# A change to a kernel

A Trainium2 kernel in raw Bass. Each change is traced through the code before it is run; then its result is given, and at the end why.

## The inputs

From the reference program:

~~~python
kernel_name = 'mk_adaln_d1_jaxref_r8_2cc42c'
~~~

The reference program's inputs, by name, type and shape:

~~~text
L0_attn_x: float32 [4, 512, 128]
L0_attn_Wq: float32 [128, 128]
L0_attn_bq: float32 [128]
L0_attn_Wk: float32 [128, 128]
L0_attn_bk: float32 [128]
L0_attn_Wv: float32 [128, 128]
L0_attn_bv: float32 [128]
L0_attn_Wo: float32 [128, 128]
L0_attn_bo: float32 [128]
L0_ffn_Wm: float32 [128, 128]
L0_ffn_bm: float32 [128]
L0_ffn_expert_emb: float32 [16, 16]
L0_ffn_W1: float32 [16, 16, 64]
L0_ffn_b1: float32 [16, 64]
L0_ffn_W2: float32 [16, 64, 16]
L0_ffn_b2: float32 [16, 16]
L0_ffn_Wo: float32 [128, 128]
L0_ffn_bo: float32 [128]
L0_c: float32 [4, 128]
L0_wmod: float32 [128, 768]
~~~

## The kernel

This version passes the check below. Parts that the changes do not touch are left out, as marked.

~~~python
from contextlib import ExitStack
import numpy as np
import concourse.bass as bass
from concourse import mybir
ALU = mybir.AluOpType
ACT = mybir.ActivationFunctionType
AX = mybir.AxisListType
BF16 = mybir.dt.bfloat16
F32 = mybir.dt.float32
P = 128
NB, T, D = 4, 512, 128
TT = T // P
NH, HS = 16, 8
NR = HS // 2
NP = NH // 2
BLK = 64
NS = T // BLK
NG = 2
GP = NP // NG
VW = P // GP
FH, FD, NE, FI = 8, 16, 16, 64
NEP = NE // 2
HR = 32
EPS = 1e-5
SCALE = float(np.float32(1.0) / np.sqrt(np.float32(HS)))
MASKED = -1e30
TAKEN = -3e38
BF16_ONES = float(np.array([0x3F803F80], np.uint32).view(np.float32)[0])
PARTS_L = (0, 0, 0, 1, 1, 2)
PARTS_R = (0, 1, 2, 0, 1, 0)
NC = len(PARTS_L)
SHIFT = 6
TROWS = NC * FD + 3
def columns(*widths):
    out, at = {}, 0
    for name, w in widths:
        out[name] = (at, at + w)
        at += w
    return out, at
A_COLS, A_W = columns(("we", P), ("wd", P), ("wv", D), ("cos", T), ("sin", T), ("be", 1), ("bd", 1),
                      ("cT", NB), ("wmod", 6 * D), ("bv", D))
B_COLS, B_W = columns(("woT", D), ("bout", D), ("wm", D), ("bm", 1), ("emb", D), ("w2", NEP * HR),
                      ("b2", 2), ("wof", 2 * D), ("bof", D), ("sum", HR), ("first", NE), ("keep", 2))
LN_LINKS, ROPE_LINKS, SHIFT_LINKS, NORM_LINKS, SPLIT_LINKS, ROUTE_LINKS = 7, 4, 4, 2, 3, 14
MAX_UNITS = [(s, k, n) for s in reversed(range(NS))
             for n in [min(GP, T // (BLK * (s + 1)))] for k in range(0, GP, n)]
SCORE_UNITS = [(s, 2 * k, 2, 1) for s in range(4) for k in range(2)] + [
    (4, 0, GP, 2), (5, 0, GP, 2), (6, 0, GP, GP), (7, 0, GP, GP)]
NU = len(SCORE_UNITS)
TURN_AT, ROUTE_AT = 16, 20
EARLY = 4
STEPS = [(hp, half) for hp in range(FH // 2) for half in range(2)]
EH = NEP // 2
UNITS = NG * NU + len(STEPS) * EH
RING = 8
CONSUMED = NG * NS + 2 * len(STEPS)
GMS = 2 * FH
HALVES = 2 * len(STEPS)
MAXIMA = [[("max", g, u) for u in range(len(MAX_UNITS))] for g in range(NG)]
MAXIMA = MAXIMA[0] + MAXIMA[1][:6] + [("mT", 0)] + MAXIMA[1][6:] + [("mT", 1)]
CHUNKS = {}
# ... lines 62 to 65 left out
PREPARE = ["xT", "ue", "uo"]
MISC = {"first": PREPARE + ["v0", "v1"] + MAXIMA,
# ... lines 68 to 72 left out
MISC_N = len(MISC["loop"])
MISC_START = {"first": 0, "second": len(MISC["first"]), "loop": len(MISC["first"]) + len(MISC["second"])}
# ... lines 75 to 77 left out
SOFT, EXPERT = NG * NU, len(STEPS) * EH
CONSUMER = {"softmax": [u // NU * NS + SCORE_UNITS[u % NU][0] for u in range(SOFT)],
            "experts": [2 * (u // EH) + 1 for u in range(EXPERT)]}
GROUPS = {"softmax": NG * NS, "experts": 2 * len(STEPS)}
assert SOFT % RING == 0 and EXPERT % RING == 0
def softmax_at(m, turn=None):
    if turn is None and m == 0:
        return 0, 0, None
    b = m - 1 if turn is None else turn
    return UNITS * b + SOFT, CONSUMED * b + GROUPS["softmax"], "experts"
def experts_at(b, last=False):
    if last:
        return UNITS * b + SOFT, CONSUMED * b + GROUPS["softmax"], "experts"
    return UNITS * b + 2 * SOFT, CONSUMED * b + 2 * GROUPS["softmax"], "softmax"
def weighted(n):
    hp, half = STEPS[n // 2]
    return 2 * hp + n % 2, half
Q_BLOCKS = [[(c, 0) for c in range(4)], [(c, 0) for c in range(4, NC)] + [(c, 1) for c in range(NC)]]
STACKED = {"k_dense": 16 * NC, "q_block0": 16 * len(Q_BLOCKS[0]), "q_block1": 16 * len(Q_BLOCKS[1]), "q_dense": 16 * NC, "k_block": 32 * NC}
CREDIT = {
    "misc_read": 2, "ring_read": 2, "nm_ready": NG,
    "k_dense_stacked": STACKED["k_dense"], "q_block0_stacked": 0, "q_block1_stacked": STACKED["q_block1"], "q_dense_stacked": STACKED["q_dense"],
    "k_block_stacked": 0, "shift_stacked0": 96,
    "shift_stacked1": 96, "t_stacked": 16 * NC, "gm_ready0": GMS // 2, "gm_ready1": GMS // 2, "biased": GMS // 2, "stored": 16,
}
def build(nc, x, pack_a, pack_b, w1_rows, shift_ones, out):
    with ExitStack() as ctx:
        def sb(name, shape, dt=F32):
            return ctx.enter_context(nc.sbuf_tensor(name, shape, dt))
        big = ctx.enter_context(nc.psum_tensor("big", [P, 4, T], F32))
        misc = ctx.enter_context(nc.psum_tensor("misc", [P, 2, T], F32))
        acc = ctx.enter_context(nc.psum_tensor("acc", [P, 2, T], F32))
        ca = sb("ca", [P, A_W])
        cb = sb("cb", [P, B_W])
        A = {k: ca[:, a:b] for k, (a, b) in A_COLS.items()}
        B = {k: cb[:, a:b] for k, (a, b) in B_COLS.items()}
        w2 = B["w2"].rearrange("p (e c) -> p e c", e=NEP)
        wof = B["wof"].rearrange("p (k c) -> p k c", k=2)
        xs = sb("xs", [P, NB, TT, D])
        ident = sb("ident", [P, P])
        tabled = sb("tabled", [P, 1])
        marked = sb("marked", [P, 1])
        minus_half = sb("minus_half", [P, TT])
        identb = sb("identb", [P, P], BF16)
        later_key = sb("later_key", [P, BLK], BF16)
        earlier_query = sb("earlier_query", [P, BLK], BF16)
        sil = sb("sil", [P, 3, NB])
        mod = sb("mod", [P, 6, NB])
        modb = sb("modb", [P, 2, 6])
        gate = sb("gate", [P, 2, NB, D])
        wog = sb("wog", [P, D])
        bog = sb("bog", [P, D])
        wofg = sb("wofg", [P, 2, D])
        bofg = sb("bofg", [P, D])
        stats = sb("stats", [P, 2, TT, 6])
        mean = sb("mean", [P, 2, TT])
# ... lines 134 to 141 left out
        qk = [sb(f"qk{j}", [P, T], BF16) for j in range(3)]
        q_dense = sb("q_dense", [P, NP, T], BF16)
        k_dense = sb("k_dense", [P, NP, T], BF16)
        qk_turned = [sb(f"qk_turned{j}", [P, BLK, NS], BF16) for j in range(3)]
        q_block = sb("q_block", [P, NP, 2, BLK * NS], BF16)
        k_block = sb("k_block", [P, NP, 2, BLK * NS], BF16)
        vals = sb("vals", [P, NP, NS, VW])
        mx = sb("mx", [P, NG, GP, NS])
        nm = sb("nm", [GP * NS, NG, 3, P], BF16)
        nmr = sb("nmr", [GP * NS, P])
        ring = sb("ring", [P, RING, 2 * T])
        osb = sb("osb", [P, T])
# ... lines 154 to 172 left out
        combT = sb("combT", [P, 2, T])
        sums = [osb, yT]
        biased = [osb[:, :], yT[:, :]]
        hT2 = rot
        osum = lg[:, :, :].rearrange("p (t h) e -> p t (h e)", t=TT)
        gsign = gm[:, 0, :].rearrange("p (b d) -> p b d", b=NB)
        gabs = [gm[:, 1 + k, :].rearrange("p (b d) -> p b d", b=NB) for k in range(2)]
        silb = gm[:, 3, :].rearrange("p (b d) -> p b d", b=NB)
        w1f = gm[:, 4:6, :].rearrange("p a t -> p (a t)")
        w1p = gm[:, 6, :].bitcast(BF16)
        s = {n: ctx.enter_context(nc.semaphore(n)) for n in (
            "a_loaded", "b_loaded", "x0_loaded", "x_loaded", "w1_loaded", "ones_loaded",
            "zeroed", "cleared", "marks", "tabled", "shapes_ready", "exp_ready", "abs_ready", "sil_ready", "mod_ready",
            "gates_filled", "setup_link", "modb_ready", "w1_ready",
            "var_ready", "pow_ready", "xn_ready", "out_gates", "expert_gates", "xb_ready", "x1b_ready",
            "misc_filled", "misc_read", "ring_filled", "ring_read", "consumed", "acc_read",
            "qk_ready", "qk_turned", "k_dense_stacked", "q_block0_stacked", "q_block1_stacked", "q_dense_stacked", "k_block_stacked", "nm_ready",
            "shift_stacked0", "shift_stacked1", "tp_ready", "t_stacked", "ex_ready", "w_ready",
            "gm_ready0", "gm_ready1", "biased", "stored", "ln_link", "rope_link", "shift_link", "norm_link", "split_link",
            "route_link")}
        w_spread = [ctx.enter_context(nc.semaphore(f"w_spread{k}")) for k in range(GMS)]
        shift_stacked = [s["shift_stacked0"], s["shift_stacked1"]]
        def use_of(here, name):
            return MISC_START[here[0]] + MISC[here[0]].index(name)
        def bank(here, name):
            return misc[:, use_of(here, name) % 2, :]
        def wait_bank_free(eng, here, name):
            eng.wait_ge(s["misc_read"], here[1] * MISC_N + use_of(here, name) + 1)
        def wait_filled(eng, here, name):
            eng.wait_ge(s["misc_filled"], here[1] * MISC_N + use_of(here, name) + 1)
        def wait_read(eng, here, name):
            eng.wait_ge(s["misc_read"], here[1] * MISC_N + use_of(here, name) + 1 + CREDIT["misc_read"])
        def wait_stacked(eng, stack, b):
            name = f"{stack}_stacked"
            if isinstance(b, int) and b * STACKED[stack] + CREDIT[name] == 0:
                return
            eng.wait_ge(s[name], b * STACKED[stack] + CREDIT[name])
        def wait_consumed(eng, phase, c):
            eng.wait_ge(s["consumed"], phase[1] + c + 1)
        def wait_slot_free(eng, kind, phase, u):
            if u >= RING:
                wait_consumed(eng, phase, CONSUMER[kind][u - RING])
            elif phase[2]:
                wait_consumed(eng, phase, CONSUMER[phase[2]][u - RING] - GROUPS[phase[2]])
        def wait_softmax_over(eng, m, turn=None):
            if turn is not None:
                wait_consumed(eng, softmax_at(None, turn), GROUPS["softmax"] - 1)
            elif m:
                wait_consumed(eng, softmax_at(m - 1), GROUPS["softmax"] - 1)
        def block_diagonal(eng, dst, c, a, j, at, stack):
            r = SHIFT + 2 * NR * c + NR * a
            turned = qk_turned[j][at + 32 * a:at + 32 * a + 32, :, :].rearrange("r q s -> r (q s)")
            eng.dma_start(dst[r:r + NR, :, a, :], turned).then_inc(s[f"{stack}_stacked"], 16)
        def wait_weighted(eng, b, n):
            eng.wait_ge(s[f"gm_ready{n % 2}"], b * (GMS // 2) + n // 2 + 1 + GMS // 2)
        def wait_taken(eng, b, n):
            if n % 2:
                eng.wait_ge(s["biased"], b * (GMS // 2) + n // 2 + 1 + GMS // 2)
            else:
                wait_weighted(eng, b, n)
        block = ctx.enter_context(nc.Block())
        @block.sync
        def _(sp):
# ... lines 236 to 242 left out
            for n in ("k_dense_stacked", "q_block1_stacked", "q_dense_stacked", "shift_stacked0", "shift_stacked1", "t_stacked", "stored"):
                sp.sem_inc(s[n], CREDIT[n])
            sp.wait_ge(s["zeroed"], 1)
            sp.dma_start(k_block[0:SHIFT].rearrange("r p a t -> r (p a t)").bitcast(F32), shift_ones).then_inc(s["ones_loaded"], 16)
            def wait_part(link, per, before, b, j):
                if j < 2:
                    sp.wait_ge(s[link], b * per + before + 2 * j + 1)
                else:
                    sp.wait_ge(s["qk_ready" if link == "rope_link" else "tp_ready"], b + 1)
            def dense(dst, parts, at, done, b=None):
                last = -1
                for c, j in sorted(enumerate(parts), key=lambda x: x[1]):
                    if b is not None and j != last:
                        wait_part("rope_link", ROPE_LINKS, 1, b, j)
                        last = j
                    r = SHIFT + 2 * NR * c
                    sp.dma_start(dst[r:r + 2 * NR, :, :], qk[j][at:at + 64, :]).then_inc(s[done], 16)
            def stack_k(b):
                dense(k_dense, PARTS_R, 64, "k_dense_stacked", b)
            def stack_q_block(b):
                sp.wait_ge(s["qk_turned"], 3 * b + 3)
                for c, a in Q_BLOCKS[1]:
                    block_diagonal(sp, q_block, c, a, PARTS_L[c], 0, "q_block1")
            def stack_q(b, turn=None):
                wait_softmax_over(sp, b, turn)
                dense(q_dense, PARTS_L, 0, "q_dense_stacked")
            def stack_shift(b):
                for g in range(NG):
                    sp.wait_ge(s["nm_ready"], b * NG + g + 1 + CREDIT["nm_ready"])
                    for a in range(2):
                        for j in range(3):
                            r = 3 * a + j
                            sp.dma_start(q_dense[r:r + 1, GP * g:GP * g + GP, :],
                                         nm[:, g, j, BLK * a:BLK * a + BLK]).then_inc(shift_stacked[g], 16)
            def stack_tokens(b):
                last = -1
                for c, j in enumerate(PARTS_L):
                    if j != last:
                        wait_part("split_link", SPLIT_LINKS, 0, b, j)
                        last = j
                    sp.dma_start(tstack[FD * c:FD * c + FD, :, :], tp[j][:, :]).then_inc(s["t_stacked"], 16)
            def spread_weights(here):
                wait_read(sp, here, "wT")
                for n in range(GMS):
                    h, half = weighted(n)
                    r = 32 * (h // 2) + 2 * (h % 2) + half
                    src = wT[r:r + 29:4, :].unsqueeze(1).to_broadcast([NE // 2, FD, T])
                    sp.dma_start(gm[:, n, :], src).then_inc(w_spread[n], 16)
            def store(here):
                wait_read(sp, here, "fo")
                ov = out.rearrange("b (t p) d -> b p t d", p=P)
                sp.dma_start(ov[here[1]], osum).then_inc(s["stored"], 16)
            sp.wait_ge(s["cleared"], 2)
            stack_k(0)
            sp.wait_ge(s["zeroed"], 2)
            stack_q_block(0)
            stack_q(0)
# ... lines 300 to 308 left out
                stack_q_block(b + 2)
                spread_weights(here)
                stack_q(b + 2, b)
                stack_shift(b + 2)
                store(here)
            for here in (("late", NB - 2), ("last", NB - 1)):
                stack_tokens(here[1])
                spread_weights(here)
                store(here)
            sp.wait_ge(s["stored"], 16 * NB + CREDIT["stored"])
        @block.gpsimd
        def _(pool):
            for t in (later_key, earlier_query, ident, identb):
                pool.memset(t[:, :], 0.0)
            pool.memset(minus_half[:, :], -0.5).then_inc(s["shapes_ready"], 1)
            pool.wait_ge(s["shapes_ready"], 1)
            for t in (ident, identb):
                pool.affine_select(out=t[:, :], in_=t[:, :], compare_op=ALU.not_equal, fill=1.0, base=0,
                                   pattern=[[-1, P]], channel_multiplier=1).then_inc(s["shapes_ready"], 1)
            for h in range(2):
                rows = slice(BLK * h, BLK * h + BLK)
                pool.wait_ge(s["shapes_ready"], 3 + 2 * h)
                pool.affine_select(out=later_key[rows], in_=later_key[rows], compare_op=ALU.is_ge, fill=MASKED,
                                   base=0, pattern=[[-1, BLK]], channel_multiplier=1).then_inc(s["shapes_ready"], 1)
                pool.affine_select(out=earlier_query[rows], in_=earlier_query[rows], compare_op=ALU.is_ge,
                                   fill=MASKED, base=0, pattern=[[1, BLK]],
                                   channel_multiplier=-1).then_inc(s["shapes_ready"], 1)
            pool.wait_ge(s["shapes_ready"], 7)
            pool.memset(k_block[:].rearrange("r p a t -> r (p a t)").bitcast(F32), 0.0).then_inc(s["zeroed"], 1)
            pool.memset(q_block[:].rearrange("r p a t -> r (p a t)").bitcast(F32), 0.0).then_inc(s["zeroed"], 1)
            pool.wait_ge(s["zeroed"], 2)
            def mark():
                pool.tensor_tensor(marked[:, 0:1], minus_half[:, 0:1], minus_half[:, 1:2], ALU.add)\
                    .then_inc(s["marks"], 1)
            def stack_q(b):
                if not isinstance(b, int):
                    pool.wait_ge(s["marks"], 2 * b)
                pool.wait_ge(s["qk_turned"], 3 * b + 3)
                mark()
                for c, a in Q_BLOCKS[0]:
                    block_diagonal(pool, q_block, c, a, PARTS_L[c], 0, "q_block0")
            K_BLOCKS = [(c, a, j) for c, j in enumerate(PARTS_R) for a in range(2)]
            def stack_k(b, turn=None):
                pool.wait_ge(s["marks"], 2 * b + 1)
                wait_softmax_over(pool, b, turn)
                mark()
            def k_blocks(blocks):
                for c, a, j in blocks:
                    block_diagonal(pool, k_block, c, a, j, 64, "k_block")
            def rsqrt(n, norm):
                pool.wait_ge(s["var_ready"], n + 1)
                pool.tensor_tensor(rpow[:, norm, :], var[:, norm, :], minus_half[:, :], ALU.pow).then_inc(s["pow_ready"], 1)
            def fold_out(b, here=None):
                if here:
                    wait_read(pool, here, "ao")
                ready = s["out_gates"]
                pool.tensor_tensor(wog[:, :], B["woT"], gate[:, 0, b, :], ALU.mult).then_inc(ready, 1)
                pool.tensor_tensor(bog[:, :], B["bout"], gate[:, 0, b, :], ALU.mult).then_inc(ready, 1)
                pool.wait_ge(ready, 2 * b + 2)
                pool.tensor_tensor(xb[:, :, :], xs[:, b, :, :],
                                   bog[:, :].unsqueeze(1).to_broadcast([P, TT, D]), ALU.add).then_inc(s["xb_ready"], 1)
            def fold_experts(here):
                b = here[1]
                pool.wait_ge(s["misc_read"], b * MISC_N + MISC_START[here[0]] + CREDIT["misc_read"])
                ready = s["expert_gates"]
                pool.tensor_tensor(bofg[:, :], B["bof"], gate[:, 1, b, :], ALU.mult).then_inc(ready, 1)
                for k in range(2):
                    pool.tensor_tensor(wofg[:, k, :], wof[:, k, :], gate[:, 1, b, :], ALU.mult).then_inc(ready, 1)
            def add_bias(here):
                b = here[1]
                wait_read(pool, here, "ao")
                pool.wait_ge(s["expert_gates"], 3 * b + 1)
                pool.tensor_tensor(x1b[:, :, :], x1[:, :, :],
                                   bofg[:, :].unsqueeze(1).to_broadcast([P, TT, D]), ALU.add).then_inc(s["x1b_ready"], 1)
            def experts_out(b, blocks=()):
                blocks = list(blocks)
                for n in range(1, GMS, 2):
                    pool.wait_ge(w_spread[n], 16 * b + 32)
                    pool.wait_ge(s["gm_ready1"], b * (GMS // 2) + n // 2 + GMS // 2)
                    wait_taken(pool, b, n)
                    pool.tensor_tensor(gm[:, n, :], biased[n // 2 % 2], gm[:, n, :], ALU.mult).then_inc(s["gm_ready1"], 1)
                    k_blocks(blocks[:2])
                    del blocks[:2]
# ... lines 392 to 419 left out
            fold_out(NB - 1, here)
            add_bias(here)
            experts_out(NB - 2)
            here = ("last", NB - 1)
            fold_experts(here)
            rsqrt(2 * NB - 1, 1)
            add_bias(here)
            experts_out(NB - 1)
        @block.scalar
        def _(act):
            act.sem_inc(s["ring_read"], CREDIT["ring_read"])
            act.sem_inc(s["biased"], CREDIT["biased"])
            act.wait_ge(s["a_loaded"], 16)
            act.activation(sil[:, 0, :], A["cT"], ACT.Exp, scale=-1.0).then_inc(s["exp_ready"], 1)
            act.wait_ge(s["gates_filled"], 1)
            for k in range(2):
                act.activation(gabs[k], big[:, 1 + k, :].rearrange("p (b d) -> p b d", b=NB), ACT.Abs)\
                   .then_inc(s["abs_ready"], 1)
            def transform(kind, phase, u, src, dst, func, scale):
                act.wait_ge(s["ring_filled"], phase[0] + u + 1)
                wait_slot_free(act, kind, phase, u)
                act.activation(dst, src, func, scale=scale).then_inc(s["ring_read"], 1)
            def turn(b):
                for stack in ("q_block0", "q_block1", "k_block"):
                    wait_stacked(act, stack, b)
                act.wait_ge(s["qk_ready"], b + 1)
                for j in range(3):
                    act.copy(qk_turned[j][:, :, :],
                             qk[j][:, :].rearrange("r (s q) -> r q s", q=BLK)).then_inc(s["qk_turned"], 1)
            def softmax(phase, between):
                for u in range(SOFT):
                    if u in between:
                        between[u]()
                    blk, _, n, per = SCORE_UNITS[u % NU]
                    w = per * (T - BLK * blk)
                    src = big[:, 2 * (u % 2):2 * (u % 2) + n // per, 0:w]
                    dst = ring[:, u % RING, 0:w * (n // per)].rearrange("p (k w) -> p k w", w=w)
                    transform("softmax", phase, u, src, dst, ACT.Exp, SCALE)
            def take_sums(phase):
                for g in range(NG):
                    wait_consumed(act, phase, NS * g + NS - 1)
                    act.copy(sums[g][:, :], acc[:, g, :]).then_inc(s["acc_read"], 1)
            def route(here):
                wait_read(act, here, "lg")
                act.activation(ex[:, :, :], lg[:, :, :], ACT.Exp).then_inc(s["ex_ready"], 1)
            def load_table(func):
                act.activation(tabled[:, 0:1], minus_half[:, 0:1], func).then_inc(s["tabled"], 1)
            def add_bias(b, phase, n):
                _, half = weighted(n)
                wait_consumed(act, phase, n)
                wait_weighted(act, b, n - 4)
                act.activation(biased[n // 2 % 2], acc[:, 1, :], ACT.Identity,
                               bias=B["b2"][:, half:half + 1]).then_inc(s["biased"], 1)
            def experts(b, phase):
                act.wait_ge(s["tabled"], 2 * b + 1)
                load_table(ACT.Gelu)
                for u in range(EXPERT):
                    src = big[:, 2 * (u % 2):2 * (u % 2) + 2, :]
                    dst = ring[:, u % RING, :].rearrange("p (k w) -> p k w", k=2)
                    transform("experts", phase, u, src, dst, ACT.Gelu, 1.0)
                    n = u // 2 - 2
                    if u % 2 and n > 0 and n % 2:
                        add_bias(b, phase, n)
                add_bias(b, phase, GMS - 1)
                act.wait_ge(s["tabled"], 2 * b + 2)
                load_table(ACT.Exp)
            act.wait_ge(s["shapes_ready"], 1)
            load_table(ACT.Exp)
            turn(0)
            softmax(softmax_at(0), {TURN_AT: lambda: turn(1)})
            take_sums(softmax_at(0))
            for b in range(NB - 2):
                softmax(softmax_at(None, b), {TURN_AT: lambda: turn(b + 2), ROUTE_AT: lambda: route(("loop", b))})
                take_sums(softmax_at(None, b))
                experts(b, experts_at(b))
            softmax(softmax_at(NB - 1), {ROUTE_AT: lambda: route(("late", NB - 2))})
            take_sums(softmax_at(NB - 1))
            experts(NB - 2, experts_at(NB - 2))
            route(("last", NB - 1))
            experts(NB - 1, experts_at(NB - 1, last=True))
        @block.vector
        def _(dve):
            for n in ("misc_read", "nm_ready", "gm_ready0"):
                dve.sem_inc(s[n], CREDIT[n])
            def links(name, per, b, part=0, parts=1):
                done = [part * (per // parts)]
                def link(ins):
                    done[0] += 1
                    assert done[0] <= (part + 1) * (per // parts)
                    ins.then_inc(s[name], 1)
                    dve.wait_ge(s[name], b * per + done[0])
                return link
            link = links("setup_link", 100, 0)
            for t in (k_dense, q_dense):
                dve.memset(t[:].rearrange("r p t -> r (p t)").bitcast(F32), 0.0).then_inc(s["cleared"], 1)
            link(dve.memset(vals[:].rearrange("q p s w -> q (p s w)"), 0.0))
            dve.wait_ge(s["exp_ready"], 1)
            link(dve.tensor_scalar(sil[:, 1, :], sil[:, 0, :], 1.0, None, ALU.add))
            link(dve.reciprocal(sil[:, 0, :], sil[:, 1, :]))
            link(dve.tensor_tensor(sil[:, 2, :], sil[:, 0, :], A["cT"], ALU.mult))
            dve.tensor_copy(silb, sil[:, 2, :].unsqueeze(2).to_broadcast([P, NB, P])).then_inc(s["sil_ready"], 1)
            dve.wait_ge(s["mod_ready"], 1)
            link(dve.tensor_copy(mod[:].rearrange("p k b -> p (k b)"), big[:, 0, 0:6 * NB]))
            for k in (1, 4):
                link(dve.tensor_scalar(mod[:, k, :], mod[:, k, :], 1.0, None, ALU.add))
            for a in range(2):
                link(dve.memset(vals[BLK * a:BLK * a + BLK, :, :, (HS + 1) * a + HS:(HS + 1) * a + HS + 1], 1.0))
            def fold_gates():
                dve.wait_ge(s["abs_ready"], 2)
                for k in range(2):
                    raw = big[:, 1 + k, :].rearrange("p (b d) -> p b d", b=NB)
                    link(dve.tensor_scalar(gsign, raw, 0.0, 2.0, ALU.is_ge, ALU.mult))
                    link(dve.tensor_scalar(gabs[k], gabs[k], 0.25, None, ALU.max))
                    link(dve.scalar_tensor_tensor(out=gate[:, k, :, :].rearrange("p b d -> p (b d)"),
                                                  in0=gm[:, 0, :], scalar=-1.0, in1=gm[:, 1 + k, :],
                                                  op0=ALU.add, op1=ALU.mult))
                dve.sem_inc(s["gates_filled"], 1)
            def cut_weights():
                link(dve.memset(tstack[96:P].rearrange("r h t -> r (h t)").bitcast(F32),
                                BF16_ONES))
                dve.wait_ge(s["b_loaded"], 16)
                dve.wait_ge(s["w1_loaded"], 16)
                less1, less2 = B["keep"][:, 0:1], B["keep"][:, 1:2]
                link(dve.tensor_copy(w1p, w1f))
                link(dve.scalar_tensor_tensor(out=w1f, in0=w1p, scalar=less1, in1=w1f, op0=ALU.mult, op1=ALU.add))
                link(dve.tensor_copy(w1p, w1f))
                link(dve.scalar_tensor_tensor(out=w1s[:, :], in0=w1p, scalar=less2, in1=w1f, op0=ALU.mult, op1=ALU.add))
                dve.sem_inc(s["w1_ready"], 1)
# ... lines 548 to 562 left out
            def normalise(src, n, norm, link):
# ... lines 564 to 573 left out
                ins.then_inc(s["xn_ready"], 1)
            def modulate(norm, dst, here, unit, n):
                scale, shift = modb[:, norm, 3 * norm + 1:3 * norm + 2], modb[:, norm, 3 * norm:3 * norm + 1]
                dve.wait_ge(s["modb_ready"], n + 1)
                wait_filled(dve, here, unit)
                dve.tensor_scalar(dst[:, :], bank(here, unit), scale, shift, ALU.mult, ALU.add).then_inc(s["misc_read"], 1)
            def cut(src, parts, link, done):
                link(dve.tensor_copy(parts[0][:, :], src))
                link(dve.tensor_tensor(rest[:, :], src, parts[0][:, :], ALU.subtract))
                link(dve.tensor_copy(parts[1][:, :], rest[:, :]))
                dve.tensor_tensor(parts[2][:, :], rest[:, :], parts[1][:, :], ALU.subtract).then_inc(s[done], 1)
            def rotate(here, b):
# ... lines 586 to 596 left out
                cut(rot[:, :], qk, link, "qk_ready")
            def values(here, b, turn=None):
                wait_softmax_over(dve, b, turn)
                for k in range(2):
                    unit = f"v{k}"
                    wait_filled(dve, here, unit)
                    src = bank(here, unit).rearrange("q (s p a d) -> q s p a d", s=4, p=NP, a=2)
                    bv = A["bv"].rearrange("q (p a d) -> q p a d", p=NP, a=2)
                    for a in range(2):
                        h = slice(BLK * a, BLK * a + BLK)
                        dst = vals[h, :, 4 * k:4 * k + 4, (HS + 1) * a:(HS + 1) * a + HS]
                        ins = dve.tensor_tensor(
                            dst.rearrange("q p s d -> q s p d"), src[h, :, :, a, :],
                            bv[h, :, a, :].unsqueeze(1).to_broadcast([BLK, 4, NP, HS]), ALU.add)
                    ins.then_inc(s["misc_read"], 1)
            def maximum(here, g, u):
                blk, k, n = MAX_UNITS[u]
                w = BLK * (blk + 1)
                unit = ("max", g, u)
                wait_filled(dve, here, unit)
                src = bank(here, unit)[:, 0:n * w].rearrange("p (n w) -> p n w", w=w)
                dve.tensor_reduce(mx[:, g, k:k + n, blk], src, AX.X, ALU.max).then_inc(s["misc_read"], 1)
            def maxima(here, b, uses):
                for use in uses:
                    if use[0] == "max":
                        maximum(here, *use[1:])
                    else:
                        shift(here, b, use[1])
# ... lines 625 to 636 left out
            def divide(here, m, g):
                link = links("norm_link", NORM_LINKS, m, g, NG)
                unit = ("oT", g)
                wait_filled(dve, here, unit)
                rows = bank(here, unit).rearrange("p (k c) -> p k c", c=VW)[:, :, 0:2 * (HS + 1)]
                rows = rows.rearrange("p k (a d) -> p k a d", a=2)
                link(dve.reciprocal(rden[:, g], rows[:, :, :, HS]))
                dve.tensor_tensor(y[:, :, g], rows[:, :, :, 0:HS].rearrange("p (t k) a d -> p t k a d", k=GP),
                                  rden[:, g].rearrange("p (t k) a -> p t k a", k=GP).unsqueeze(4)
                                  .to_broadcast([P, TT, GP, 2, HS]),
                                  ALU.mult).then_inc(s["misc_read"], 1)
            def turn_output(here):
                wait_filled(dve, here, "yT")
                dve.tensor_copy(yT[:, :], bank(here, "yT")).then_inc(s["misc_read"], 1)
            def residual(here):
                dve.wait_ge(s["xb_ready"], here[1] + 1)
                wait_filled(dve, here, "ao")
                dve.tensor_tensor(x1[:].rearrange("p t d -> p (t d)"), bank(here, "ao"),
                                  xb[:].rearrange("p t d -> p (t d)"), ALU.add).then_inc(s["misc_read"], 1)
                wait_read(dve, here, "ao")
            def tokens(here):
                b = here[1]
                link = links("split_link", SPLIT_LINKS, b)
                wait_filled(dve, here, "tT")
                dve.tensor_scalar(tf[:, :], bank(here, "tT"), B["bm"], None, ALU.add).then_inc(s["misc_read"], 1)
                wait_read(dve, here, "tT")
                dve.wait_ge(s["t_stacked"], 16 * NC * b + CREDIT["t_stacked"])
                cut(tf[:, :], tp, link, "tp_ready")
# ... lines 665 to 668 left out
                def wide(t):
                    return t[:, :].unsqueeze(2).to_broadcast([P, n, NE])
# ... lines 671 to 699 left out
            def take_weights(here):
                wait_filled(dve, here, "wT")
                for k in range(GMS):
                    dve.wait_ge(w_spread[k], 16 * here[1] + 16)
                dve.tensor_copy(wT[:, :], bank(here, "wT")).then_inc(s["misc_read"], 1)
            def comb(here, k):
                wait_filled(dve, here, f"cb{k}")
                dve.tensor_copy(combT[:, k, :], bank(here, f"cb{k}")).then_inc(s["misc_read"], 1)
            def experts_out(here, phase, ahead=False):
                b = here[1]
                for n in range(GMS):
# ... lines 711 to 791 left out
            experts_out(here, experts_at(NB - 1, last=True))
        @block.tensor
        def _(pe):
            def matmul(dst, lhsT, rhs, start=True, stop=True):
                return pe.matmul(dst, lhsT, rhs, start=start, stop=stop)
            pe.wait_ge(s["a_loaded"], 16)
            pe.wait_ge(s["sil_ready"], 1)
            for k in range(6):
                ins = matmul(big[:, 0, NB * k:NB * k + NB], A["wmod"][:, D * k:D * k + D], sil[:, 2, :])
            ins.then_inc(s["mod_ready"], 1)
            for k, at in enumerate((2, 5)):
                for b in range(NB):
                    ins = matmul(big[:, 1 + k, D * b:D * b + D], silb[:, b, :], A["wmod"][:, D * at:D * at + D])
            ins.then_inc(s["gates_filled"], 1)
            pe.wait_ge(s["shapes_ready"], 7)
            def filled(ins):
                ins.then_inc(s["misc_filled"], 1)
            def transposed(here, unit, tiles):
                wait_bank_free(pe, here, unit)
                for t, src in enumerate(tiles):
                    ins = pe.transpose(bank(here, unit)[0:P, P * t:P * t + P], src, ident[:, :])
                filled(ins)
            def norm1(here, n):
                pe.wait_ge(s["xn_ready"], n + 1)
                transposed(here, "xT", [xn[:, t, :] for t in range(TT)])
            def project(here):
                wait_read(pe, here, "xT")
                for unit, w in (("ue", "we"), ("uo", "wd")):
                    wait_bank_free(pe, here, unit)
                    filled(matmul(bank(here, unit), A[w], hT[:, :]))
            def values(here):
                for k in range(2):
                    unit = f"v{k}"
                    wait_bank_free(pe, here, unit)
                    for j in range(4):
                        at = BLK * (4 * k + j)
                        for a in range(2):
                            ins = matmul(bank(here, unit)[BLK * a:BLK * a + BLK, D * j:D * j + D], hT[:, at:at + BLK], A["wv"])
                    filled(ins)
            def blocks(stack, p, blk):
                return stack[:, p, :, :].rearrange("r a t -> r (a t)")[:, blk:2 * T:NS]
            def maxima(here, uses):
                for use in uses:
                    wait_bank_free(pe, here, use)
                    dst = bank(here, use)
                    g = use[1]
                    if use[0] == "mT":
                        wait_read(pe, here, ("max", g, len(MAX_UNITS) - 1))
                        filled(pe.transpose(dst[0:GP * NS, 0:P], mx[:, g].rearrange("p k s -> p (k s)"), ident[:, :]))
                        continue
                    blk, k, n = MAX_UNITS[use[2]]
                    w, at = BLK * (blk + 1), BLK * blk
                    for j in range(n):
                        p = GP * g + k + j
                        matmul(dst[:, w * j:w * j + w], blocks(q_block, p, blk), k_dense[:, p, 0:w], stop=False)
                        ins = matmul(dst[:, w * j + at:w * j + w], identb[:, :], later_key[:, :], start=False)
                    filled(ins)
            def scores(phase, u):
                g = u // NU
                blk, k0, n, per = SCORE_UNITS[u % NU]
                w, at = T - BLK * blk, BLK * blk
                pe.wait_ge(s["ring_read"], phase[0] + u + 1)
                for j in range(n):
                    p = GP * g + k0 + j
                    bk, col = 2 * (u % 2) + j // per, (j % per) * w
                    matmul(big[:, bk, col:col + w], blocks(k_block, p, blk), q_dense[:, p, at:T], stop=False)
                    ins = matmul(big[:, bk, col:col + BLK], identb[:, :], earlier_query[:, :], start=False)
                ins.then_inc(s["ring_filled"], 1)
            def weigh(m, phase, g, blk):
                units = [u for u in range(NU) if SCORE_UNITS[u][0] == blk]
                pe.wait_ge(s["ring_read"], phase[0] + g * NU + units[-1] + 1 + CREDIT["ring_read"])
                w = T - BLK * blk
                if blk == 0 and phase[2]:
                    pe.wait_ge(s["acc_read"], NG * m)
                    wait_taken(pe, m - 1, g - 2)
                for k in range(GP):
                    u = next(x for x in units if SCORE_UNITS[x][1] <= k < SCORE_UNITS[x][1] + SCORE_UNITS[x][2])
                    at = (k - SCORE_UNITS[u][1]) * w
                    ins = matmul(acc[VW * k:VW * k + VW, g, BLK * blk:T], vals[:, GP * g + k, blk, :],
                                 ring[:, (g * NU + u) % RING, at:at + w], start=(blk == 0), stop=(blk == NS - 1))
                ins.then_inc(s["consumed"], 1)
            def sums_out(here, m, g):
                pe.wait_ge(s["acc_read"], NG * m + g + 1)
                transposed(here, ("oT", g), [sums[g][:, P * t:P * t + P] for t in range(TT)])
            def early_scores(m, phase, k):
                if k == 0:
                    wait_stacked(pe, "q_dense", m + 1)
                    wait_stacked(pe, "k_block", m + 1)
                    pe.wait_ge(shift_stacked[0], 96 * (m + 1) + CREDIT["shift_stacked0"])
                for u in range(EARLY // 2 * k, EARLY // 2 * (k + 1)):
                    scores(phase, u)
            def softmax(m, phase, between):
                late = []
                for g in range(NG):
                    if g:
                        pe.wait_ge(shift_stacked[g], 96 * (m + 1) + CREDIT["shift_stacked0"])
                    for blk in range(NS):
                        for u in range(NU):
                            if SCORE_UNITS[u][0] == blk and (g or u >= EARLY):
                                scores(phase, g * NU + u)
                        if late:
                            weigh(m, phase, *late.pop())
                        late.append((g, blk))
                        if (g, blk) in between:
                            between[g, blk]()
                weigh(m, phase, *late.pop())
            def turn_output(here):
                transposed(here, "yT", [y[:, t].rearrange("p g k a d -> p (g k a d)") for t in range(TT)])
            def project_out(here):
                wait_bank_free(pe, here, "ao")
                wait_read(pe, here, "yT")
                pe.wait_ge(s["out_gates"], 2 * here[1] + 2)
                for t in range(TT):
                    ins = matmul(bank(here, "ao")[:, D * t:D * t + D], yT[:, P * t:P * t + P], wog[:, :])
                filled(ins)
            def turn_residual(here, n):
                pe.wait_ge(s["xn_ready"], n + 1)
                transposed(here, "x1T", [xn[:, t, :] for t in range(TT)])
            def tokens(here):
                wait_bank_free(pe, here, "tT")
                wait_read(pe, here, "x1T")
                filled(matmul(bank(here, "tT"), B["wm"], hT2[:, :]))
            def logits(here):
                wait_bank_free(pe, here, "lg")
                wait_read(pe, here, "tT")
                for t in range(TT):
                    ins = matmul(bank(here, "lg")[:, P * t:P * t + P], tf[:, P * t:P * t + P], B["emb"])
                filled(ins)
            def routed(here):
                pe.wait_ge(s["w_ready"], here[1] + 1)
                transposed(here, "wT", [second[:, FH * t:FH * t + FH, :].rearrange("p h e -> p (h e)") for t in range(TT)])
            def hidden(phase, step, e):
                hp, half = STEPS[step]
                u = EH * step + e
                pe.wait_ge(s["ring_read"], phase[0] + u + 1)
                at = 2 * FI * (EH * half + e)
                for k in range(2):
                    ins = matmul(big[:, 2 * (u % 2) + k, :], w1s[:, at:at + 2 * FI], tstack[:, 2 * hp + k, :])
                ins.then_inc(s["ring_filled"], 1)
            def outputs(b, phase, sums_read, step, k):
                hp, half = STEPS[step]
                u0 = EH * step
                n = 2 * step + k
                pe.wait_ge(s["ring_read"], phase[0] + u0 + EH + CREDIT["ring_read"])
                pe.wait_ge(s["acc_read"], sums_read)
                wait_taken(pe, b, n - 2)
                for e in range(EH):
                    ins = matmul(acc[HR * e:HR * e + HR, n % 2, :], w2[:, EH * half + e, :],
                                 ring[:, (u0 + e) % RING, T * k:T * k + T])
                ins.then_inc(s["consumed"], 1)
            def combine(here, k):
# ... lines 943 to 951 left out
                filled(ins)
            def experts(here, phase, sums_read, ahead=False, next_sums=None):
                b = here[1]
                pe.wait_ge(s["t_stacked"], 16 * NC * (b + 1) + CREDIT["t_stacked"])
                for t in range(HALVES + 2):
# ... lines 957 to 966 left out
                    maxima(here, units[2:])
                    if t == 0 and next_sums is not None:
                        sums_out(here, next_sums, 0)
                    if t == 2:
                        routed(here)
                        if next_sums is not None:
                            sums_out(here, next_sums, 1)
                        if ahead:
                            values(here)
                            wait_stacked(pe, "k_dense", b + 3)
                            wait_stacked(pe, "q_block0", b + 3)
                            wait_stacked(pe, "q_block1", b + 3)
# ... lines 979 to 981 left out
                if ahead:
                    maxima(here, CHUNKS[HALVES + 1])
                    early_scores(b + 2, softmax_at(None, b + 1), 0)
                combine(here, 1)
                if ahead:
                    early_scores(b + 2, softmax_at(None, b + 1), 1)
                wait_bank_free(pe, here, "fo")
                pe.wait_ge(s["expert_gates"], 3 * b + 3)
                wait_read(pe, here, "cb1")
                for t in range(TT):
                    for k in range(2):
                        ins = matmul(bank(here, "fo")[:, D * t:D * t + D], combT[:, k, P * t:P * t + P], wofg[:, k, :],
                                     start=(k == 0), stop=(k == 1))
                filled(ins)
            here = ("first", 0)
            norm1(here, 0)
            project(here)
            values(here)
            for stack in ("k_dense", "q_block0", "q_block1"):
                wait_stacked(pe, stack, 1)
            maxima(here, MAXIMA)
            pe.wait_ge(s["ones_loaded"], 16)
            pe.wait_ge(s["gates_filled"], 2)
            for k in range(2):
                early_scores(0, softmax_at(0), k)
            here = ("second", 0)
            softmax(0, softmax_at(0), {(0, 3): lambda: norm1(here, 1), (0, 4): lambda: project(here)})
            for g in range(NG):
                sums_out(here, 0, g)
            values(here)
            for stack in ("k_dense", "q_block0", "q_block1"):
                wait_stacked(pe, stack, 2)
            maxima(here, MAXIMA)
            for k in range(2):
                early_scores(1, softmax_at(1), k)
            pe.wait_ge(s["w1_ready"], 1)
            for b in range(NB - 2):
                here = ("loop", b)
                turn_output(here)
                softmax(b + 1, softmax_at(None, b), {
                    (0, 0): lambda: project_out(here), (0, 3): lambda: norm1(here, 2 * b + 2),
                    (0, 4): lambda: project(here), (0, 6): lambda: turn_residual(here, 2 * b + 3),
# ... lines 1024 to 1038 left out
def lay_out(i):
    f = np.float32
    def col(v):
        return np.asarray(v, f).reshape(-1, 1)
    def rows(v, n=P):
        return np.broadcast_to(np.asarray(v, f).reshape(1, -1), (n, np.size(v)))
    heads = np.array([(2 * p + a) * HS + 2 * r for a in range(2) for r in range(NR) for p in range(NP)])
    wq, wk = np.asarray(i["L0_attn_Wq"]).T, np.asarray(i["L0_attn_Wk"]).T
    bq, bk = np.asarray(i["L0_attn_bq"]), np.asarray(i["L0_attn_bk"])
# ... lines 1048 to 1091 left out
def kernel(**inputs):
    import concourse.bacc as bacc
    from concourse.bass_utils import run_bass_kernel_spmd
    nc = bacc.Bacc("TRN2", target_bir_lowering=False, num_devices=1)
    arrays, args = {}, []
    for name, a in lay_out(inputs).items():
        arrays[f"in_{name}"] = np.ascontiguousarray(a)
        args.append(nc.dram_tensor(f"in_{name}", a.shape, mybir.dt.from_np(a.dtype), kind="ExternalInput").ap())
    out = nc.dram_tensor("out", (NB, T, D), F32, kind="ExternalOutput").ap()
    build(nc, *args, out)
    r = run_bass_kernel_spmd(nc, [arrays], core_ids=[0])
    return r.results[0]["out"]
~~~

## The check

Each version is built for the chip and then run in the instruction-level simulator with its race detector on. The run must end, and the outputs must be finite and agree with the reference within bounds. A version can fail by a data race, a semaphore race, a deadlock, NaN or inf, wrong values, a read of memory that it has not written, or a refusal by the build. The simulator fills memory that was never written with NaN and refuses most reads of bytes that still belong to an earlier tile. The race detector takes semaphore waits and drains, with what follows from them, as order. Queue order serves between TensorE's matmuls and transposes, except in the row-tile case below; on another engine it does not order a compute instruction's write after an earlier compute instruction's read, whatever the distance. It also counts as data races, when nothing orders them, two engines on one PSUM bank and 32-partition quadrant, reads included; two matmuls from different row tiles of one tiling mode into one bank and quadrant; and two Pool instructions in which different Q7 cores both read or both write the same 16 partitions, the cores being counted from each operand's start partition. A wait on an engine's compute instruction covers its earlier compute instructions. Most reads of SBUF or PSUM bytes last written under another tensor's name are refused, padding included.

## Change 1, to the kernel above

~~~diff
--- before.py
+++ after.py
@@ -118,7 +118,7 @@
         tabled = sb("tabled", [P, 1])
         marked = sb("marked", [P, 1])
         minus_half = sb("minus_half", [P, TT])
-        identb = sb("identb", [P, P], BF16)
+        identb = sb("identb", [P, BLK], BF16)
         later_key = sb("later_key", [P, BLK], BF16)
         earlier_query = sb("earlier_query", [P, BLK], BF16)
         sil = sb("sil", [P, 3, NB])
@@ -182,7 +182,7 @@
         w1p = gm[:, 6, :].bitcast(BF16)
         s = {n: ctx.enter_context(nc.semaphore(n)) for n in (
             "a_loaded", "b_loaded", "x0_loaded", "x_loaded", "w1_loaded", "ones_loaded",
-            "zeroed", "cleared", "marks", "tabled", "shapes_ready", "exp_ready", "abs_ready", "sil_ready", "mod_ready",
+            "zeroed", "cleared", "marks", "tabled", "shapes_ready", "masks_laid", "exp_ready", "abs_ready", "sil_ready", "mod_ready",
             "gates_filled", "setup_link", "modb_ready", "w1_ready",
             "var_ready", "pow_ready", "xn_ready", "out_gates", "expert_gates", "xb_ready", "x1b_ready",
             "misc_filled", "misc_read", "ring_filled", "ring_read", "consumed", "acc_read",
@@ -318,24 +318,24 @@
             sp.wait_ge(s["stored"], 16 * NB + CREDIT["stored"])
         @block.gpsimd
         def _(pool):
-            for t in (later_key, earlier_query, ident, identb):
+            for t in (later_key, earlier_query, identb, ident):
                 pool.memset(t[:, :], 0.0)
             pool.memset(minus_half[:, :], -0.5).then_inc(s["shapes_ready"], 1)
             pool.wait_ge(s["shapes_ready"], 1)
-            for t in (ident, identb):
-                pool.affine_select(out=t[:, :], in_=t[:, :], compare_op=ALU.not_equal, fill=1.0, base=0,
-                                   pattern=[[-1, P]], channel_multiplier=1).then_inc(s["shapes_ready"], 1)
-            for h in range(2):
-                rows = slice(BLK * h, BLK * h + BLK)
-                pool.wait_ge(s["shapes_ready"], 3 + 2 * h)
-                pool.affine_select(out=later_key[rows], in_=later_key[rows], compare_op=ALU.is_ge, fill=MASKED,
-                                   base=0, pattern=[[-1, BLK]], channel_multiplier=1).then_inc(s["shapes_ready"], 1)
-                pool.affine_select(out=earlier_query[rows], in_=earlier_query[rows], compare_op=ALU.is_ge,
-                                   fill=MASKED, base=0, pattern=[[1, BLK]],
-                                   channel_multiplier=-1).then_inc(s["shapes_ready"], 1)
-            pool.wait_ge(s["shapes_ready"], 7)
-            pool.memset(k_block[:].rearrange("r p a t -> r (p a t)").bitcast(F32), 0.0).then_inc(s["zeroed"], 1)
-            pool.memset(q_block[:].rearrange("r p a t -> r (p a t)").bitcast(F32), 0.0).then_inc(s["zeroed"], 1)
+            pool.affine_select(out=ident[:, :], in_=ident[:, :], compare_op=ALU.not_equal, fill=1.0, base=0,
+                               pattern=[[-1, P]], channel_multiplier=1).then_inc(s["shapes_ready"], 1)
+            pool.wait_ge(s["shapes_ready"], 2)
+            rows = slice(BLK, P)
+            pool.affine_select(out=later_key[rows], in_=later_key[rows], compare_op=ALU.is_ge, fill=MASKED,
+                               base=0, pattern=[[-1, BLK]], channel_multiplier=1).then_inc(s["shapes_ready"], 1)
+            pool.affine_select(out=identb[rows], in_=identb[rows], compare_op=ALU.not_equal, fill=1.0, base=0,
+                               pattern=[[-1, BLK]], channel_multiplier=1).then_inc(s["shapes_ready"], 1)
+            pool.affine_select(out=earlier_query[rows], in_=earlier_query[rows], compare_op=ALU.is_ge,
+                               fill=MASKED, base=0, pattern=[[1, BLK]],
+                               channel_multiplier=-1).then_inc(s["shapes_ready"], 1)
+            pool.wait_ge(s["shapes_ready"], 5)
+            pool.memset(k_block[0:BLK].rearrange("r p a t -> r (p a t)").bitcast(F32), 0.0).then_inc(s["zeroed"], 1)
+            pool.memset(q_block[0:BLK].rearrange("r p a t -> r (p a t)").bitcast(F32), 0.0).then_inc(s["zeroed"], 1)
             pool.wait_ge(s["zeroed"], 2)
             def mark():
                 pool.tensor_tensor(marked[:, 0:1], minus_half[:, 0:1], minus_half[:, 1:2], ALU.add)\
@@ -429,6 +429,12 @@
         def _(act):
             act.sem_inc(s["ring_read"], CREDIT["ring_read"])
             act.sem_inc(s["biased"], CREDIT["biased"])
+            def lay_masks(dense, later, block):
+                act.copy(dense[BLK:P].rearrange("r p (s t) -> r (p s) t", t=BLK),
+                         later[BLK:P].unsqueeze(1).to_broadcast([BLK, NP * NS, BLK])).then_inc(s["masks_laid"], 1)
+                act.copy(block[BLK:P].rearrange("r p a (q s) -> r (p a) q s", s=NS),
+                         identb[BLK:P].unsqueeze(1).unsqueeze(3).to_broadcast([BLK, 2 * NP, BLK, NS]))\
+                   .then_inc(s["masks_laid"], 1)
             act.wait_ge(s["a_loaded"], 16)
             act.activation(sil[:, 0, :], A["cT"], ACT.Exp, scale=-1.0).then_inc(s["exp_ready"], 1)
             act.wait_ge(s["gates_filled"], 1)
@@ -483,9 +489,11 @@
                 add_bias(b, phase, GMS - 1)
                 act.wait_ge(s["tabled"], 2 * b + 2)
                 load_table(ACT.Exp)
-            act.wait_ge(s["shapes_ready"], 1)
+            act.wait_ge(s["shapes_ready"], 5)
             load_table(ACT.Exp)
+            lay_masks(k_dense, later_key, q_block)
             turn(0)
+            lay_masks(q_dense, earlier_query, k_block)
             softmax(softmax_at(0), {TURN_AT: lambda: turn(1)})
             take_sums(softmax_at(0))
             for b in range(NB - 2):
@@ -511,7 +519,7 @@
                 return link
             link = links("setup_link", 100, 0)
             for t in (k_dense, q_dense):
-                dve.memset(t[:].rearrange("r p t -> r (p t)").bitcast(F32), 0.0).then_inc(s["cleared"], 1)
+                dve.memset(t[0:BLK].rearrange("r p t -> r (p t)").bitcast(F32), 0.0).then_inc(s["cleared"], 1)
             link(dve.memset(vals[:].rearrange("q p s w -> q (p s w)"), 0.0))
             dve.wait_ge(s["exp_ready"], 1)
             link(dve.tensor_scalar(sil[:, 1, :], sil[:, 0, :], 1.0, None, ALU.add))
@@ -803,7 +811,7 @@
                 for b in range(NB):
                     ins = matmul(big[:, 1 + k, D * b:D * b + D], silb[:, b, :], A["wmod"][:, D * at:D * at + D])
             ins.then_inc(s["gates_filled"], 1)
-            pe.wait_ge(s["shapes_ready"], 7)
+            pe.wait_ge(s["shapes_ready"], 5)
             def filled(ins):
                 ins.then_inc(s["misc_filled"], 1)
             def transposed(here, unit, tiles):
@@ -830,6 +838,11 @@
                     filled(ins)
             def blocks(stack, p, blk):
                 return stack[:, p, :, :].rearrange("r a t -> r (a t)")[:, blk:2 * T:NS]
+            def scored(dst, block, dense, free, diagonal):
+                if free is not None:
+                    at, w = free
+                    matmul(dst[:, at:at + w], block[0:BLK], dense[0:BLK, at:at + w])
+                return matmul(dst[:, diagonal:diagonal + BLK], block, dense[:, diagonal:diagonal + BLK])
             def maxima(here, uses):
                 for use in uses:
                     wait_bank_free(pe, here, use)
@@ -843,8 +856,8 @@
                     w, at = BLK * (blk + 1), BLK * blk
                     for j in range(n):
                         p = GP * g + k + j
-                        matmul(dst[:, w * j:w * j + w], blocks(q_block, p, blk), k_dense[:, p, 0:w], stop=False)
-                        ins = matmul(dst[:, w * j + at:w * j + w], identb[:, :], later_key[:, :], start=False)
+                        ins = scored(dst[:, w * j:w * j + w], blocks(q_block, p, blk), k_dense[:, p, 0:w],
+                                     (0, at) if blk else None, at)
                     filled(ins)
             def scores(phase, u):
                 g = u // NU
@@ -854,8 +867,8 @@
                 for j in range(n):
                     p = GP * g + k0 + j
                     bk, col = 2 * (u % 2) + j // per, (j % per) * w
-                    matmul(big[:, bk, col:col + w], blocks(k_block, p, blk), q_dense[:, p, at:T], stop=False)
-                    ins = matmul(big[:, bk, col:col + BLK], identb[:, :], earlier_query[:, :], start=False)
+                    ins = scored(big[:, bk, col:col + w], blocks(k_block, p, blk), q_dense[:, p, at:T],
+                                 (BLK, w - BLK) if w > BLK else None, 0)
                 ins.then_inc(s["ring_filled"], 1)
             def weigh(m, phase, g, blk):
                 units = [u for u in range(NU) if SCORE_UNITS[u][0] == blk]
@@ -999,8 +1012,10 @@
             values(here)
             for stack in ("k_dense", "q_block0", "q_block1"):
                 wait_stacked(pe, stack, 1)
+            pe.wait_ge(s["masks_laid"], 2)
             maxima(here, MAXIMA)
             pe.wait_ge(s["ones_loaded"], 16)
+            pe.wait_ge(s["masks_laid"], 4)
             pe.wait_ge(s["gates_filled"], 2)
             for k in range(2):
                 early_scores(0, softmax_at(0), k)
~~~

### Trace

1. The diff, hunk by hunk.
- `identb` shrinks from [128, 128] to [128, 64] bf16.
- New semaphore `masks_laid`.
- Pool setup: one select on `ident`, then three on rows 64:128 of `later_key`, `identb`, `earlier_query`. `shapes_ready` ends at 5. The `k_block` and `q_block` memsets cover rows 0:64 only.
- ScalarE gains `lay_masks`: two copies into rows 64:128 of a dense stack and a block stack, each adding 1 to `masks_laid`.
- ScalarE waits `shapes_ready` 5, lays `k_dense`/`q_block` before `turn(0)` and `q_dense`/`k_block` after it.
- VectorE clears `k_dense`, `q_dense` on rows 0:64 only.
- TensorE waits `shapes_ready` 5.
- New `scored`: a 64-row matmul for the free columns, a 128-row matmul for the diagonal, both start and stop.
- `maxima` (banks of `misc`) and `scores` (banks of `big`) call `scored`.
- TensorE waits `masks_laid` 2 before `maxima`, 4 before `early_scores`.

2. Does `shapes_ready` reach 5, with every value unambiguous? The `minus_half` memset gives 1, the `ident` select 2, the three selects 3, 4, 5. All come from Pool. The waits in view ask for 1, 2 and 5; none asks for 3 or 4, and none for the old 7. `pool.wait_ge(s["shapes_ready"], 1)` covers the four earlier memsets, so each select reads zeroed data. The Pool lines 392 to 419 are left out. The counts agree.

3. Do Pool instructions meet on the same 16 partitions from different Q7 cores? Cores count from each operand's start partition. The `ident` select starts at 0; the three selects start at 64, so core 0 serves partitions 64 to 79. `pool.wait_ge(s["shapes_ready"], 2)` separates these. The three selects among themselves all start at 64 with 64 rows: same cores, same partitions. The two memsets on rows 0:64 follow the wait for 5 and share one mapping; `pool.wait_ge(s["zeroed"], 2)` separates them from `mark`. Each change of mapping has a wait in front.

4. Who writes every row of the four stacks before TensorE reads 128 rows? Rows 0:64: memsets, signalled by `cleared` and `zeroed`, then DMAs. `dense` writes r = 6 + 8c to r + 8, last c = 5: rows 46 to 53. `block_diagonal` writes r = 6 + 8c + 4a, last 50 to 53. Shift rows are 0 to 5. No DMA reaches row 64, so the masks laid once survive all four batches. Rows 64:128: only `lay_masks`, under the stacks' own names. First copy: `r (p s) t` is 8·8 = 64 groups of 64 columns, the full 8 × 512, and the source broadcasts to [64, 64, 64]. Second copy: `(p a)` = 16, q = 64, s = 8, the full 8 × 2 × 512, source [64, 16, 64, 8]. All bytes are written, and partitions 64:128 are disjoint from the memset and DMA rows, so those writers need no order against ScalarE.

5. Are ScalarE's reads and TensorE's later reads ordered? `act.wait_ge(s["shapes_ready"], 5)` precedes both calls. `masks_laid` goes 1, 2 (`k_dense`, `q_block`), then 3, 4 (`q_dense`, `k_block`), all from ScalarE. `maxima` reads `q_block` and `k_dense` after the wait for 2; `scores` reads `k_block` and `q_dense` after the wait for 4. Neighbours on ScalarE: `load_table` writes `tabled`, `turn` writes `qk_turned`; no shared bytes. Cycle? The first call's own wait, for `shapes_ready` 5, needs only Pool. The second follows `turn(0)`, which needs `qk_ready` 1 from `rotate`, fed by `project`, which TensorE issues before either new wait. `rotate` is partly left out. Nothing in view closes a cycle.

6. Are the operands legal? SBUF bf16 to SBUF bf16 on ScalarE, input and output both starting at partition 64, dim 0 plus three free dims at most. `(p s)` merges since p steps 512 and s steps 64 with count 8; `(p a)` merges likewise. Matmul: `block[0:BLK]` is K = 64, M = 128; `dense[0:BLK, ...]` starts at the same partition 0; N is at most 448. SBUF use only shrinks.

7. Do the values match? `blocks` takes columns blk, blk + 8, … of 1024: column i = 64a + q at s = blk. Rows 64 + r hold `identb[64 + r, q]`, 1 where r = q, given channel index counted from the operand's start, as the old h = 1 selects needed. The diagonal product adds `later[64 + q, t]` to output row 64a + q for both a, the same mask as the old identity matmul.
`maxima`, blk = 7, n = 1: w = 512, at = 448, free columns 0:448, diagonal 448:512. blk = 3, n = 2: w = 256, free 0:192, diagonal 192:256. blk = 0: free None. The dense diagonal sits at s = blk, a whole mask copy.
`scores`, blk = 0: w = 512, free 64:512, diagonal 0:64. blk = 7: w = 64, free None. Free columns add no mask since rows 64:128 are excluded. Every column is written once.

8. Do two start matmuls in one bank harm each other? The Trainium skill, "PSUM — Partial Sum Buffer", states that a first matmul clears written-bits of the bank, not data, and overwrites its own columns. Nothing accumulates in these banks afterwards, and every matmul into `misc` or `big` in view starts its own group. The earlier columns keep their data.

9. Do the two matmuls of `scored` count as different row tiles in one bank? They alternate without a wait: K = 64 at rows 0:64, then K = 128 at rows 0:128, then K = 64 again for j + 1, all into one bank on all four quadrants. The check counts "two matmuls from different row tiles of one tiling mode". All K = 64 matmuls start at partition 0, hence one row tile. The K = 128 matmul is the full array, another mode, and it covers rows 0:64 as well. The Trainium skill, "TensorE: Matmul & The Clock Gate", puts the row position at the operands' start partition and has matmuls start and end in program order; both have position 0. For the mixed 64/128 pair specifically, the Trainium skill does not say more. By the check's wording queue order serves.

10. What went with the removed lines? The accumulate of `identb` × mask, whose sources were guarded by `shapes_ready` 7; TensorE still waits for 5 for `ident`. `ins` of `scored` is the last matmul, so `misc_filled` and `ring_filled` fire on it as before. Any use of `identb` in `combine` or `experts` is left out.

11. Weighing. Counts, coverage and values close on printed lines. The riskiest new access is TensorE's read of rows 64:128 of the four stacks, closed by `pe.wait_ge(s["masks_laid"], 2)` and `pe.wait_ge(s["masks_laid"], 4)`. The residual doubt is the unwaited 64-row/128-row pair in one bank, which would show as a data race, and after it the four-dimensional broadcast copy at build. The forecast is a pass.

Verdict before the run: it passes the check (chance of passing: 74 in 100).

### Result

The version passed the check. It also gave the right result on a Trainium2 chip.

## Why change 1 passed

A near version failed with a data race:

~~~text
RaceCondition: Serialization hazard (Pool instruction with Q7 core 0 reading SBUF partitions 64-79 then Pool instruction with Q7 core 4 reading SBUF partitions 64-79): the earlier instruction is Pool instruction #13 and engine Pool is only synchronized with Pool instructions through #9 when the current instruction issues; two Q7 cores both reading, or both writing, the same 16 SBUF partitions at the same time can corrupt data and hang the Pool engine (seen on trn2 hardware). Make the Pool engine wait for the earlier instruction's completion before it issues the current one.
Earlier instruction:
[cut]
~~~

From that version to this one:

~~~diff
--- before.py
+++ after.py
@@ -323,4 +323,7 @@
             pool.memset(minus_half[:, :], -0.5).then_inc(s["shapes_ready"], 1)
             pool.wait_ge(s["shapes_ready"], 1)
+            pool.affine_select(out=ident[:, :], in_=ident[:, :], compare_op=ALU.not_equal, fill=1.0, base=0,
+                               pattern=[[-1, P]], channel_multiplier=1).then_inc(s["shapes_ready"], 1)
+            pool.wait_ge(s["shapes_ready"], 2)
             rows = slice(BLK, P)
             pool.affine_select(out=later_key[rows], in_=later_key[rows], compare_op=ALU.is_ge, fill=MASKED,
@@ -331,6 +334,4 @@
                                fill=MASKED, base=0, pattern=[[1, BLK]],
                                channel_multiplier=-1).then_inc(s["shapes_ready"], 1)
-            pool.affine_select(out=ident[:, :], in_=ident[:, :], compare_op=ALU.not_equal, fill=1.0, base=0,
-                               pattern=[[-1, P]], channel_multiplier=1).then_inc(s["shapes_ready"], 1)
             pool.wait_ge(s["shapes_ready"], 5)
             pool.memset(k_block[0:BLK].rearrange("r p a t -> r (p a t)").bitcast(F32), 0.0).then_inc(s["zeroed"], 1)
~~~

The weakest place is the rewritten Pool setup, where operands starting at partition 0 and at partition 64 alternate. The rule comes from the check and the message: two Q7 cores may not both read, or both write, the same 16 partitions without a wait or an explicit drain between, cores counted from each operand's start partition. For `ident[:, :]`, partitions 64-79 fall to core 4; for `rows = slice(BLK, P)` they fall to core 0. Here `pool.wait_ge(s["shapes_ready"], 2)` holds the three `rows` selects until the `ident` select completes.

In the near version the `ident` select followed the three `rows` selects with no wait: core 0, then core 4, on 64-79, ordered only "through #9". #13 is one of those three, since no other Pool compute instruction in view reads from partition 64 on; which of them is not printed. The original kernel separated such selects with `pool.wait_ge(s["shapes_ready"], 3 + 2 * h)`.

The Trainium skill, "GPSIMD Engine Reference", agrees that consecutive Pool instructions are no barrier between cores. On trn2 this has been seen to corrupt data and hang the engine, as the message says; the near version was not run on a chip.

TensorE's reads of rows 64:128 of the stacks are held by `pe.wait_ge(s["masks_laid"], 2)` and `pe.wait_ge(s["masks_laid"], 4)`. This version's chip run gave the right result.

The trace in hindsight. Two sentences are wrong, though the conclusions they serve hold. Step 8 says that nothing accumulates afterwards and that every matmul into `misc` or `big` in view starts its own group: the `fo` matmuls go into a `misc` bank with `start=(k == 0)`, so the one with k = 1 accumulates. Each such pair opens with its own start, so the masks are not touched by it. Step 9 puts j + 1 into the same bank always: in `scores` units with `per` 1 it goes to the next bank. Step 3 decided it: it mapped core 0 to partitions 64-79 and closed on `pool.wait_ge(s["shapes_ready"], 2)`, the line the near version lacked. Recounts hold: `shapes_ready` 5, last DMA row 53, N at most 448. Step 11 ranked the `masks_laid` reads riskiest; the near run points to the Pool selects instead. The result settles both doubts of step 11: the 64-row/128-row pair in one bank raised no race, and the broadcast copy built. Steps 2, 5 and 10 rested partly on left-out lines; step 7 inferred the select's channel numbering from the old h = 1 selects, which the right values confirm.

To carry over. When a change reorders or reslices Pool instructions, compare the start partitions of neighbouring ones. Where they differ and the partition ranges overlap, look between them for a wait that covers the earlier one (on it or on a later Pool compute instruction) or an explicit drain, even if the tensors are different.
